# A change to a kernel

A Trainium2 kernel in raw Bass. Each change is traced through the code before it is run; then its result is given, and at the end why.

## The inputs

From the reference program:

~~~python
kernel_name = 'mk_conv_preact_d4_conv_nhwc16_r4_50ad56'
~~~

The reference program's inputs, by name, type and shape:

~~~text
x: float32 [4, 128, 128, 16]
L0_conv_h0: float32 [16, 16, 1, 1]
L0_conv_numerators: float32 [4, 16, 16, 8, 8]
L0_conv_denumerator: float32 [16, 16, 8, 8]
L1_conv_Wq: float32 [8, 8, 16, 4096]
L1_conv_bq: float32 [4096]
L1_conv_Wk: float32 [8, 8, 16, 4096]
L1_conv_bk: float32 [4096]
L1_conv_Wv: float32 [8, 8, 16, 4096]
L1_conv_bv: float32 [4096]
L1_conv_ln_scale: float32 [16]
L1_conv_ln_bias: float32 [16]
L1_conv_Wout: float32 [8, 8, 64, 1024]
L1_conv_bout: float32 [1024]
L2_conv_filters: float32 [3, 3, 16, 16]
L2_conv_bias: float32 [16]
L3_conv_h0: float32 [16, 16, 1, 1]
L3_conv_numerators: float32 [4, 16, 16, 8, 8]
L3_conv_denumerator: float32 [16, 16, 8, 8]
~~~

## The kernel

This version passes the check below. Parts that the changes do not touch are left out, as marked.

~~~python
from contextlib import ExitStack
import numpy as np
import concourse.bass as bass
from concourse import mybir
ALU = mybir.AluOpType
ACT = mybir.ActivationFunctionType
AX = mybir.AxisListType
F32 = mybir.dt.float32
def allocators(nc, ctx, prefix):
    sems = []
    def clear():
        nc.clear_and_free_semaphores(sems)
        nc.all_engine_barrier()
    ctx.callback(clear)
    def sb(name, shape, dt=F32):
        return ctx.enter_context(nc.sbuf_tensor(prefix + name, shape, dt))
    def ps(name, shape):
        return ctx.enter_context(nc.psum_tensor(prefix + name, shape, F32))
    def sem(name):
        sems.append(nc.alloc_semaphore(name=prefix + name))
        return sems[-1]
    return sb, ps, sem
L, FW, B, C = 128, 64, 4, 16
LAGS = 4
HALF = L // 2
ROW = 2 * (HALF + LAGS)
def dft_tables():
# ... lines 28 to 52 left out
    odd = tau * np.outer(n, 2 * s + 1) / (2 * L)
# ... lines 54 to 98 left out
GROUPS = L // 4
# ... lines 100 to 107 left out
def build_filters(nc, io, scratch, const):
    UNITS, PAIRS = 16, 32
# ... lines 110 to 114 left out
    KB, PIECES = L // 8, 8
    with ExitStack() as ctx:
        sb, ps, sem = allocators(nc, ctx, "f_")
# ... lines 118 to 120 left out
        rows = sb("rows", [128, 17, 2, PAIRS])
# ... lines 122 to 134 left out
        raw = early[:, 0:512].rearrange("p (t n) -> p t n", t=8)
# ... lines 136 to 142 left out
        turned, turned_out, edges_set, taps_ready = sem("turned"), sem("turned_out"), sem("edges_set"), sem("taps_ready")
# ... lines 144 to 148 left out
        stored = [sem(f"stored{k}") for k in range(2)]
        block = ctx.enter_context(nc.Block())
# ... lines 151 to 168 left out
        def _(sp):
# ... lines 170 to 182 left out
            def store(pair, jp, piece):
                if piece == 0:
                    sp.wait_ge(far_out, KB * (2 * pair + jp + 1))
                at = slice(GROUPS // PIECES * piece, GROUPS // PIECES * (piece + 1))
                sp.dma_start(scratch["filters"][at, :, pair, jp].rearrange("g p n -> p g n"),
                             stage[:, jp, at].rearrange("p g m k s -> p g (m k s)")).then_inc(stored[jp], 16)
# ... lines 189 to 251 left out
        def _(pe):
# ... lines 253 to 299 left out
        def _(act):
# ... lines 301 to 310 left out
            def rows_out(q, c, bank):
                at = blocks_of(c)
# ... lines 313 to 320 left out
            def slots_out(pair, jp, kb):
                act.wait_ge(far_ready, (2 * pair + jp) * KB + kb + 1)
                if kb == 0 and not (isinstance(pair, int) and pair == 0):
                    act.wait_ge(stored[jp], 16 * PIECES * pair)
                nc.scalar.activation(stage[:, jp, :, :, kb, :], far(slot_bank(kb)).rearrange("p g j (c s) -> p g (j c) s", c=2),
                                     ACT.Copy).then_inc(far_out, 1)
# ... lines 327 to 353 left out
            with act.Fori(1, UNITS // 2 - 1) as pair:
# ... lines 355 to 359 left out
        @block.vector
        def _(dve):
            for t in range(8):
                dve.wait_ge(turned, t + 1)
                layer, ab_, half = t // 4, t // 2 % 2, t % 2
                for h in range(2):
                    op = nc.vector.tensor_copy(
                        taps_ab[0:64, 8 * layer + 4 * h:8 * layer + 4 * h + 4, ab_].rearrange("r u (j i) -> r u j i", i=C)[:, :, :, 8 * half:8 * half + 8],
# ... lines 368 to 374 left out
            for layer in range(2):
                at = slice(8 * layer, 8 * layer + 8)
                nc.vector.tensor_tensor(h0_taps[:, at].rearrange("p q (j i) -> p q j i", i=C),
                                        taps_ab[:, at, 0].rearrange("p q (j i) -> p q j i", i=C),
                                        h0s[:, layer].rearrange("p i (q j) -> p q j i", j=2), ALU.mult).then_inc(edges_set, 1)
            dve.wait_ge(edges_set, 3)
            for layer in range(2):
                at = slice(8 * layer, 8 * layer + 8)
                nc.vector.tensor_tensor(taps_ab[:, at, 1], taps_ab[:, at, 1], h0_taps[:, at], ALU.add).then_inc(taps_ready, 1)
            def products(q, blk):
# ... lines 385 to 388 left out
                if not (isinstance(q, int) and n < DEEP):
                    dve.wait_ge(quot_ready, n + 1 - DEEP)
                nc.vector.tensor_tensor(straight[:, s, 0:f], of_ab(blk, slice(0, 2), 1), den[:, s, 0:f], ALU.mult)
# ... lines 392 to 400 left out
            def lags_rest(q, g):
                dve.wait_ge(lags_high, q * 8 + g + 1)
                split_low(nc.vector, lag_tile(1, g), mid(g % 4).rearrange("p i (k l) -> p i k l", l=LAGS), lag_tile(0, g)).then_inc(lags_low, 1)
            def step(q):
                for blk in range(0, NB, 2):
                    products(q + 1, blk)
                    products(q + 1, blk + 1)
# ... lines 408 to 411 left out
            for blk in range(0, NB, 2):
                products(0, blk)
                products(0, blk + 1)
# ... lines 415 to 420 left out
            with dve.Fori(1, UNITS - 1) as q:
# ... lines 422 to 424 left out
        @block.gpsimd
        def _(pool):
            def magnitude(q, blk):
                n, f, s = q * NB + blk, width(blk), blk % DEEP
                pool.wait_ge(den_ready, n + 1)
                if not (isinstance(q, int) and n < DEEP):
                    pool.wait_ge(rec_ready, n + 1 - DEEP)
                nc.gpsimd.tensor_tensor(mag[:, s, 0:f], sq[:, s, 0:f, 0], sq[:, s, 0:f, 1], ALU.add).then_inc(mag_ready, 1)
            def combine(q, k):
                magnitude(q, 0)
                for blk in range(NB):
                    n, f, s = q * NB + blk, width(blk), blk % DEEP
                    pool.wait_ge(prod_ready, n + 1)
                    for term, op in ((straight, ALU.add), (crossed, ALU.subtract)):
# ... lines 439 to 444 left out
                    if blk == 0 and not (isinstance(q, int) and q < 2):
# ... lines 446 to 450 left out
                pool.wait_ge(quot_ready, (q + 1) * NB)
                nc.gpsimd.tensor_tensor(spec[:, k, 0, :, 0], spec[:, k, 0, :, 0], nyq[:, 1], ALU.subtract)
                nc.gpsimd.tensor_tensor(spec[:, k, 1, :, 0], spec[:, k, 1, :, 0], nyq[:, 0], ALU.add).then_inc(spec_ready, 1)
            combine(0, 0)
            combine(1, 1)
# ... lines 456 to 462 stand in the diff
        average = sb("average", [128, 128])
        fwd_w = sb("fwd_w", [L, 2, 128])
        eps = sb("eps", [128, 1])
        stats = sb("stats", [128, 32, 6])
        dev = sb("dev", [128, 32, 2])
# ... lines 468 to 472 left out
        cols = sb("cols", [L, C, B, L])
        rows = sb("rows", [128, 4, B, 2, HALF + LAGS])
        turn = [ps(f"turn{k}", [128, 4, L]) for k in range(4)]
        freq = [ps(f"freq{k}", [128, B, L]) for k in range(2)]
        tot = ps("tot", [128, 64])
        image_in = [sem(f"image_in{b}") for b in range(B)]
        consts_in, stats_ready, zeroed = sem("consts_in"), sem("stats_ready"), sem("zeroed")
        sum_ready, mean_ready, dev_ready, sq_ready = sem("sum_ready"), sem("mean_ready"), sem("dev_ready"), sem("sq_ready")
# ... lines 481 to 486 stand in the diff
            if source is not None:
                for b in range(B):
                    sp.dma_start(image[:, b], source[b]).then_inc(image_in[b], 16)
            sp.dma_start(ident[:], const["ident"]).then_inc(consts_in, 16)
            sp.dma_start(average[:], const["average"]).then_inc(consts_in, 16)
            sp.dma_start(fwd_w[:], const["fwd_w"]).then_inc(consts_in, 16)
            for u in range(2 * C):
                i, par = u // 2, u % 2
                sp.wait_ge(rows_ready, u + 1)
# ... lines 496 to 501 stand in the diff
        def _(dve):
            dve.memset(eps[:], 1e-5)
            dve.memset(rows[:, :, :, :, 0:LAGS].rearrange("p k b q t -> p (k b q) t"), 0.0).then_inc(zeroed, 1)
            for n in range(32):
                b, g = n // 8, n % 8
                if source is not None and g == 0:
                    dve.wait_ge(image_in[b], 16)
                op = nc.vector.bn_stats(stats[:, n], image[:, b, :, 2 * g:2 * g + 2])
# ... lines 510 to 512 left out
            nc.vector.tensor_reduce(mean[:], tot[:].rearrange("p (n s) -> p n s", s=2), AX.X, ALU.add).then_inc(mean_ready, 1)
# ... lines 514 to 519 left out
            nc.vector.scalar_tensor_tensor(out=spread[:], in0=sample[:, :, :, 2], scalar=1.0 / 128, in1=dev[:],
                                           op0=ALU.mult, op1=ALU.add).then_inc(spread_ready, 1)
            dve.wait_ge(sum_ready, 2)
            nc.vector.tensor_reduce(var[:], tot[:].rearrange("p (n s) -> p n s", s=2), AX.X, ALU.add).then_inc(var_ready, 1)
            dve.wait_ge(std_ready, 1)
            nc.vector.reciprocal(rstd[:], std[:]).then_inc(rstd_ready, 1)
            dve.wait_ge(rstd_ready, 1)
            for i in range(C):
                dve.wait_ge(turn_ready, i + 1)
                for b in range(B):
                    n = 8 * b + i // 2
# ... lines 531 to 536 stand in the diff
            act.wait_ge(zeroed, 1)
            nc.scalar.activation(std[:], var[:], ACT.Sqrt, bias=eps[:, 0:1]).then_inc(std_ready, 1)
            for u in range(2 * C):
                act.wait_ge(freq_ready, u + 1)
# ... lines 541 to 546 stand in the diff
                if i >= 4:
                    pe.wait_ge(cols_ready, i - 3)
                for b in range(B):
                    mm = nc.tensor.transpose(turn[i % 4][:, b], image[:, b, :, i], ident[:])
                mm.then_inc(turn_ready, 1)
            pe.wait_ge(consts_in, 48)
            if source is not None:
                for b in range(B):
                    pe.wait_ge(image_in[b], 16)
            for i in range(4):
                turn_channel(i)
            pe.wait_ge(stats_ready, 1)
            nc.tensor.matmul(tot[:].rearrange("p (n s) -> p n s", s=2), average[:],
                             stats[:].rearrange("p n (s k) -> p n s k", k=3)[:, :, :, 1], start=True, stop=True).then_inc(sum_ready, 1)
            pe.wait_ge(mean_ready, 1)
            pe.wait_ge(spread_ready, 1)
            nc.tensor.matmul(tot[:], average[:], spread[:].rearrange("p n s -> p (n s)"), start=True, stop=True).then_inc(sum_ready, 1)
            for i in range(C):
                pe.wait_ge(cols_ready, i + 1)
                for par in range(2):
                    u = 2 * i + par
                    if u >= 2:
                        pe.wait_ge(rows_ready, u - 1)
# ... lines 570 to 587 stand in the diff
        odd = sb("odd", [128, 2, B, 1 + HALF])
        both = sb("both", [128, 2, B, HALF])
        acc = [[ps(f"acc{k}{phase}", [128, 2 * B, HALF]) for phase in range(3)] for k in range(2)]
# ... lines 591 to 634 stand in the diff
                        piece(sp, RING * n + k, k, m)
        @block.tensor
        def _(pe):
            def product(k, phase):
                for kb in range(NEAR):
                    for s in range(4):
                        rows = total[:, k, B * s:B * s + B] if phase == SUM else shifted[:, k, s, :, phase]
                        mm = nc.tensor.matmul(
                            acc[k % 2][phase][32 * s:32 * s + 32, 0:B, LAGS * kb:HALF],
                            filt[:, k, phase, :, :, 4 * kb + s].rearrange("p j c -> p (j c)"),
                            rows[:, :, 0:HALF - LAGS * kb], start=kb == 0, stop=kb == NEAR - 1)
                    if kb % 4 == 3 or kb == NEAR - 1:
                        mm.then_inc(progress, 1)
            def far_product(k):
                for phase in (EVEN, ODD):
                    for kb in range(NEAR, KB):
                        opens = phase == EVEN and kb == NEAR
                        n, at = HALF - LAGS * kb + opens, 2 * LAGS * (kb - NEAR) + phase
                        for s in range(4):
                            mm = nc.tensor.matmul(
                                direct[k % 2][32 * s:32 * s + 32, :, at:at + 2 * n].rearrange("p b (t q) -> p b q t", q=2),
                                filt[:, k, phase, :, :, 4 * kb + s].rearrange("p j c -> p (j c)"),
                                shifted[:, k, s, :, :, 0:n], start=opens, stop=phase == ODD and kb == KB - 1)
# ... lines 658 to 675 stand in the diff
                for k in range(RING):
# ... lines 677 to 700 stand in the diff
                dve.wait_ge(both_ready, RING * n + k + 1)
                nc.vector.tensor_tensor(out[:, k, :, :, 1], acc_of(k, SUM), both[:, k % 2], ALU.subtract).then_inc(parted, 1)
# ... lines 703 to 761 stand in the diff
    with ExitStack() as ctx:
        sb, ps, sem = allocators(nc, ctx, tag)
        inv_w = sb("inv_w", [128, 2, L])
        prod = sb("prod", [128, QUARTERS, 2, 4, B, L])
        img = [ps(f"img{k}", [128, 4, L]) for k in range(4)]
        consts_in, done, added, out_stored = sem("consts_in"), sem("done"), sem("added"), sem("out_stored")
        prod_in = [sem(f"prod_in{k}") for k in range(QUARTERS)]
        block = ctx.enter_context(nc.Block())
        @block.sync
        def _(sp):
            sp.dma_start(inv_w[:], const["inv_w"]).then_inc(consts_in, 16)
            for quarter in range(QUARTERS):
                for par in range(2):
                    for c in range(2):
                        sp.dma_start(prod[FW * c:FW * (c + 1), quarter, par].rearrange("p j b h -> p j (b h)"),
                                     scratch["products"][FW * par:FW * (par + 1), 4 * quarter:4 * quarter + 4, c]).then_inc(prod_in[quarter], 16)
        @block.tensor
        def _(pe):
            pe.wait_ge(consts_in, 16)
            for u, (quarter, b) in enumerate(UNITS):
                if b == 0:
                    pe.wait_ge(prod_in[quarter], 16 * 4)
                if u >= 4:
                    pe.wait_ge(added, u - 3)
                for j in range(4):
                    for par in range(2):
                        mm = nc.tensor.matmul(img[u % 4][:, j], prod[:, quarter, par, j, b], inv_w[:, par],
                                              start=par == 0, stop=par == 1)
                mm.then_inc(done, 1)
        @block.vector
        def _(dve):
            for u, (quarter, b) in enumerate(UNITS):
                dve.wait_ge(done, u + 1)
                at = image[:, b, :, 4 * quarter:4 * quarter + 4]
                nc.vector.tensor_tensor(at, at, img[u % 4][:].rearrange("p j w -> p w j"), ALU.add).then_inc(added, 1)
        @block.scalar
        def _(act):
            if out_dram is not None:
                for b in range(B):
                    act.wait_ge(added, 4 * (QUARTERS - 1) + b + 1)
                    act.dma_start(out_dram[b], image[:, b]).then_inc(out_stored, 16)
                act.wait_ge(out_stored, 16 * B)
PATCHES = 1024
N = 512
# ... lines 806 to 812 left out
def to_patches(nc, io, image, mean, rstd, raw, x, w, scratch, const, tag):
    with ExitStack() as ctx:
        sb, ps, sem = allocators(nc, ctx, tag)
# ... lines 816 to 819 left out
        ident_in, average_in, turned, moved, stored = (sem(n) for n in ("ident_in", "average_in", "turned", "moved", "stored"))
# ... lines 821 to 825 left out
        block = ctx.enter_context(nc.Block())
        @block.sync
        def _(sp):
            sp.dma_start(ident[:], const["ident"]).then_inc(ident_in, 16)
            sp.dma_start(average[:], const["average_groups"]).then_inc(average_in, 16)
            for k, name in enumerate(("Wq", "Wk")):
                sp.dma_start(raw[:, k], slabs(io[name])[0]).then_inc(next_in[k], 16)
            for half in range(2):
                sp.wait_ge(moved, 8 * half + 8)
                sp.dma_start(scratch["patches"][half], xt[:, :, N * half:N * half + N]).then_inc(stored, 16)
            sp.wait_ge(stored, 32)
        @block.tensor
        def _(pe):
            pe.wait_ge(ident_in, 16)
            for t in range(16):
                if t >= 4:
                    pe.wait_ge(moved, t - 3)
                for k in range(4):
                    b, ww = (4 * t + k) // 16, (4 * t + k) % 16
                    mm = nc.tensor.transpose(turn[t % 4][:, k], image[:, b, 8 * ww:8 * ww + 8, :].rearrange("h s c -> h (s c)"),
                                             ident[:])
                mm.then_inc(turned, 1)
            pe.wait_ge(average_in, 16)
            pe.wait_ge(stats_ready, 8 * B)
            nc.tensor.matmul(tot[:], average[:], sample[:, :, :, 1], start=True, stop=True).then_inc(sum_ready, 1)
            pe.wait_ge(step, 5)
            nc.tensor.matmul(tot[:], average[:], spread[:], start=True, stop=True).then_inc(sum_ready, 1)
        @block.scalar
        def _(act):
            for t in range(16):
                act.wait_ge(turned, t + 1)
                nc.scalar.activation(xt[:, :, 64 * t:64 * t + 64], turn[t % 4][:].rearrange("p k (h r) -> p r (k h)", r=8),
                                     ACT.Copy).then_inc(moved, 1)
            for k in range(2):
                act.wait_ge(next_in[k], 16)
                split_high(nc.scalar, w[k][:, 0], heads_of(raw[:, k], 0)).then_inc(w_high, 1)
            act.wait_ge(step, 6)
            nc.scalar.activation(std[:], var[:], ACT.Sqrt, bias=eps[:, 0:1]).then_inc(std_ready, 1)
            for b in range(2):
                act.wait_ge(scaled, b + 1)
                split_high(nc.scalar, x[:, 0, :, 256 * b:256 * b + 256], xs[:, :, 256 * b:256 * b + 256]).then_inc(x_high, 1)
        @block.gpsimd
        def _(pool):
            for k in range(2):
                pool.wait_ge(w_high, k + 1)
                split_low(nc.gpsimd, w[k][:, 1], heads_of(raw[:, k], 0), w[k][:, 0]).then_inc(w_low, 1)
        @block.vector
        def _(dve):
# ... lines 874 to 879 left out
            nc.vector.tensor_reduce(mean[:], tot[:], AX.X, ALU.add).then_inc(step, 1)
# ... lines 881 to 886 left out
            nc.vector.scalar_tensor_tensor(out=spread[:], in0=sample[:, :, :, 2], scalar=1.0 / 128, in1=dev[:],
                                           op0=ALU.mult, op1=ALU.add).then_inc(step, 1)
            dve.wait_ge(sum_ready, 2)
            nc.vector.tensor_reduce(var[:], tot[:], AX.X, ALU.add).then_inc(step, 1)
# ... lines 891 to 893 left out
            for b in range(2):
                at = slice(256 * b, 256 * b + 256)
                nc.vector.tensor_scalar(xs[:, :, at], xt[:, :, at], mean[:, b:b + 1], rstd[:, b:b + 1],
                                        ALU.subtract, ALU.mult).then_inc(scaled, 1)
            for b in range(2):
                at = slice(256 * b, 256 * b + 256)
                dve.wait_ge(x_high, b + 1)
                split_low(nc.vector, x[:, 1, :, at], xs[:, :, at], x[:, 0, :, at]).then_inc(x_low, 1)
def patch_mixer(nc, io, x, w, mean, rstd, raw, scratch, const, tag):
    STEPS, SPLITS, SLABS, SPILLED, RING = 16, 24, 12, 8, 3
# ... lines 904 to 907 left out
    with ExitStack() as ctx:
        sb, ps, sem = allocators(nc, ctx, tag)
        store = sb("store", [128, 4, 8, N])
        with nc.sbuf_tensor(tag + "sums", [128, 4, N], F32) as sums:
# ... lines 912 to 920 left out
        with nc.sbuf_tensor(tag + "spill", [128, SPILLED, N], F32) as spill:
# ... lines 922 to 945 left out
        out_high, out_low, tile_done, acc_done, summed, stored, rest_in = (sem(n) for n in (
            "out_high", "out_low", "tile_done", "acc_done", "summed", "stored", "rest_in"))
        xs_in, scaled, x_high, x_low = sem("xs_in"), sem("scaled"), sem("x_high"), sem("x_low")
        block = ctx.enter_context(nc.Block())
        @block.sync
        def _(sp):
# ... lines 952 to 1015 left out
        def _(pe):
# ... lines 1017 to 1051 left out
            def step(T):
                first = T % STEPS == 0
# ... lines 1054 to 1140 left out
        def _(act):
# ... lines 1142 to 1157 left out
            def evacuate(T, n, k):
                d, at = T % STEPS // 2, 2 * (T % 2) + k
# ... lines 1160 to 1193 left out
            def shift(half, n):
                v = USE_ORDER[n]
                at = store[:, v % 4, v // 4]
# ... lines 1197 to 1281 left out
        def _(dve):
# ... lines 1283 to 1300 left out
            def centre(half, head):
                dve.wait_ge(mean_done, 4 * half + head + 1)
                for i in range(4):
                    at = store[:, head, 2 * i:2 * i + 2]
                    nc.vector.tensor_tensor(at, at, moments[head][:].unsqueeze(1).broadcast_to([128, 2, N]),
                                            ALU.subtract).then_inc(centred, 1)
            def add_squares(half, head, first):
                n = 16 * half + 4 * head + first
                total, one, two = sums[:, head], square[:, n % 2], square[:, (n + 1) % 2]
# ... lines 1310 to 1327 left out
            def use(half, n):
                v = USE_ORDER[n]
                d, head = v // 4, v % 4
                at = store[:, head, d]
# ... lines 1332 to 1344 left out
            for half in range(2):
# ... lines 1346 to 1388 left out
                for j in range(2, 32):
                    split_out(half, j)
                    if half == 0 and j == 8:
                        dve.wait_ge(xs_in, 16)
                        for b in range(2):
                            at = slice(256 * b, 256 * b + 256)
                            nc.vector.tensor_scalar(xs[:, :, at], xs[:, :, at], mean[:, 2 + b:3 + b], rstd[:, 2 + b:3 + b],
                                                    ALU.subtract, ALU.mult).then_inc(scaled, 1)
                    if half == 0 and j == 11:
                        for b in range(2):
                            at = slice(256 * b, 256 * b + 256)
# ... lines 1400 to 1411 left out
        def _(pool):
            def add(T, k):
# ... lines 1414 to 1430 left out
            def normalise(half, n):
                v = USE_ORDER[n]
                at = store[:, v % 4, v // 4]
# ... lines 1434 to 1450 left out
def local_conv(nc, io, image, scratch, const, tag):
    with ExitStack() as ctx:
        sb, ps, sem = allocators(nc, ctx, tag)
# ... lines 1454 to 1467 left out
        acc_done, res_ready, turned, moved = sem("acc_done"), sem("res_ready"), sem("turned"), sem("moved")
# ... lines 1469 to 1472 left out
        block = ctx.enter_context(nc.Block())
        @block.sync
        def _(sp):
            for b in range(B):
                sp.dma_start(xt[:, :, 256 * b:256 * b + 256], scratch["patches"][b // 2][:, :, 256 * (b % 2):256 * (b % 2) + 256]
                             ).then_inc(xt_in[b], 16)
            sp.dma_start(average[:], const["average_groups"]).then_inc(average_in, 16)
            sp.wait_ge(border, 2)
            for b in range(B):
                sp.wait_ge(normed, b + 1)
                for dy in range(3):
                    for side in range(2):
                        rows = padded[16 * 7:128] if side == 0 else padded[0:16]
                        sp.dma_start(edge[32 * dy + 16 * side:32 * dy + 16 * side + 16, b],
                                     rows[:, b, 2 * side:2 * side + 16, dy:dy + L]).then_inc(edge_in[b], 16)
        @block.gpsimd
        def _(pool):
            pool.memset(band[:], 0.0)
            pool.memset(cross[:], 0.0).then_inc(zeroed, 1)
            pool.memset(padded[:, :, 0:18:17, :], 0.0).then_inc(border, 1)
            pool.wait_ge(border, 1)
            pool.memset(padded[:, :, :, 0:L + 2:L + 1], 0.0).then_inc(border, 1)
        @block.scalar
        def _(act):
            act.wait_ge(zeroed, 1)
            for s in range(8):
                for dx in range(3):
                    at = s + dx - 1
                    if 0 <= at < 8:
                        act.dma_start(band[C * at:C * at + C, :, C * s:C * s + C],
                                      io["filters3"][:, dx].rearrange("y i j -> i y j")).then_inc(w_in, 16)
            for dy in range(3):
                act.dma_start(cross[32 * dy:32 * dy + 16, 0:C], io["filters3"][dy, 0]).then_inc(w_in, 16)
                act.dma_start(cross[32 * dy + 16:32 * dy + 32, 7 * C:8 * C], io["filters3"][dy, 2]).then_inc(w_in, 16)
            act.dma_start(ident[:], const["ident"]).then_inc(ident_in, 16)
            for s in range(8):
                act.dma_start(bias[C * s:C * s + C, :], io["bias3"].rearrange("(c o) -> c o", o=1)).then_inc(bias_in, 16)
            act.wait_ge(step, 6)
            nc.scalar.activation(std[:], var[:], ACT.Sqrt, bias=eps[:, 0:1]).then_inc(std_ready, 1)
            for t in range(16):
                b, w4 = t // 4, t % 4
                act.wait_ge(turned, t + 1)
                nc.scalar.activation(image[:, b, 32 * w4:32 * w4 + 32, :].rearrange("h w c -> h (w c)"),
                                     turn[t % 3][:].rearrange("h a n -> h (a n)"), ACT.Copy).then_inc(moved, 1)
        @block.tensor
        def _(pe):
# ... lines 1519 to 1526 left out
            def turn_tile(t):
# ... lines 1528 to 1532 left out
                mm.then_inc(turned, 1)
# ... lines 1534 to 1547 left out
        @block.vector
        def _(dve):
# ... lines 1550 to 1555 left out
            nc.vector.tensor_reduce(mean[:], tot[:], AX.X, ALU.add).then_inc(step, 1)
# ... lines 1557 to 1562 left out
            nc.vector.scalar_tensor_tensor(out=spread[:], in0=sample[:, :, :, 2], scalar=1.0 / 128, in1=dev[:],
                                           op0=ALU.mult, op1=ALU.add).then_inc(step, 1)
            dve.wait_ge(sum_ready, 2)
            nc.vector.tensor_reduce(var[:], tot[:], AX.X, ALU.add).then_inc(step, 1)
# ... lines 1567 to 1574 left out
            for t in range(16):
                dve.wait_ge(acc_done, t + 1)
                if t >= 3:
                    dve.wait_ge(turned, t - 2)
                nc.vector.scalar_tensor_tensor(
                    out=res[:, t % 3].rearrange("p w (h r) -> p (w h) r", r=8), in0=acc[t % 3][:].rearrange("p w (h r) -> p (w h) r", r=8),
                    scalar=bias[:, 0:1], in1=xt[:, :, 64 * t:64 * t + 64].rearrange("p r n -> p n r"),
                    op0=ALU.add, op1=ALU.add).then_inc(res_ready, 1)
def build(nc, io, const, out):
    scratch = {
        "filters": nc.dram_tensor("filters_dram", (GROUPS, 128, 8, 2, 256), F32, kind="Internal").ap(),
        "spectrum": nc.dram_tensor("spectrum_dram", (2, C, L, B * ROW), F32, kind="Internal").ap(),
        "products": nc.dram_tensor("products_dram", (L, C, 2, B * L), F32, kind="Internal").ap(),
        "patches": nc.dram_tensor("patches_dram", (2, 128, 8, N), F32, kind="Internal").ap(),
    }
    build_filters(nc, io, scratch, const)
# ... lines 1591 to 1598 stand in the diff
                    to_patches(nc, io, image, mean, rstd, raw, x, (w0, w1), scratch, const, "tp_")
# ... lines 1600 to 1608 stand in the diff
    "L1_conv_Wq": "Wq", "L1_conv_bq": "bq", "L1_conv_Wk": "Wk", "L1_conv_bk": "bk", "L1_conv_Wv": "Wv", "L1_conv_bv": "bv",
    "L1_conv_ln_scale": "ln_scale", "L1_conv_ln_bias": "ln_bias", "L1_conv_Wout": "Wout", "L1_conv_bout": "bout",
    "L2_conv_filters": "filters3", "L2_conv_bias": "bias3",
    "L3_conv_h0": "h01", "L3_conv_numerators": "num1", "L3_conv_denumerator": "den1",
}
def kernel(**inputs):
# ... lines 1615 to 1619 left out
    arrays, io, const = {}, {}, {}
    for name, short in INPUTS.items():
        a = _np.ascontiguousarray(inputs[name])
        arrays[f"in_{name}"] = a
        io[short] = nc.dram_tensor(f"in_{name}", a.shape, _mybir.dt.from_np(a.dtype), kind="ExternalInput").ap()
    for layer in range(2):
        io[f"num{layer}"] = io[f"num{layer}"][0]
    for name, table in {**dft_tables(), **patch_tables()}.items():
        a = _np.ascontiguousarray(table.astype(_np.float32))
        arrays[f"const_{name}"] = a
        const[name] = nc.dram_tensor(f"const_{name}", a.shape, _mybir.dt.float32, kind="ExternalInput").ap()
    out = nc.dram_tensor("out_dram", (4, 128, 128, 16), _mybir.dt.float32, kind="ExternalOutput").ap()
    build(nc, io, const, out)
    r = _run(nc, [arrays], core_ids=[0])
    return r.results[0]["out_dram"]
~~~

## The check

Each version is built for the chip and then run in the instruction-level simulator with its race detector on. The run must end, and the outputs must be finite and agree with the reference within bounds. A version can fail by a data race, a semaphore race, a deadlock, NaN or inf, wrong values, a read of memory that it has not written, or a refusal by the build. The simulator fills memory that was never written with NaN and refuses most reads of bytes that still belong to an earlier tile.

## Change 1, to the kernel above

~~~diff
--- before.py
+++ after.py
@@ -456,7 +456,26 @@
             with pool.Fori(1, UNITS // 2) as p:
                 combine(2 * p, 0)
                 combine(2 * p + 1, 1)
-def spectrum(nc, image, source, scratch, const, tag):
+KB, RING, NEAR = L // 2 // LAGS, 4, 11
+EVEN, ODD, SUM = range(3)
+EARLY = 2
+def filter_tensor(nc, name):
+    return nc.sbuf_tensor(name, [128, RING, 3, C, 2, 4 * KB], F32)
+def load_filters(eng, filt, scratch, layer, g, k, q):
+    return eng.dma_start(filt[0:64, k, EVEN:SUM, 4 * q:4 * q + 4].rearrange("p h j c n -> p h (j c n)"),
+                         scratch["filters"][g:g + 1, :, 4 * layer + q].rearrange("o (h p) j n -> p (o h) (j n)", h=2))
+def sum_filters(eng, filt, k):
+    even, odd, both = (filt[0:64, k, phase, :, :, 0:4 * NEAR] for phase in range(3))
+    return eng.tensor_tensor(both, even, odd, ALU.add)
+def filters_of(filt, k, phases, lower, column, first):
+    some = filt[64 * lower:64 * lower + 64, k, phases, :, column, 0:4 * (NEAR if phases.start == SUM else KB)]
+    if first:
+        return some.rearrange("p h j (n s) -> p (h j) n s", s=4)[:, :, :, 1:4]
+    return some.rearrange("p h j n -> p (h j) n")
+def lower_columns(eng, filt, k, phases, column, first):
+    return eng.activation(filters_of(filt, k, phases, 1, column, first), filters_of(filt, k, phases, 0, 1 - column, first), ACT.Copy,
+                          scale=1.0 if column else -1.0)
+def spectrum(nc, image, source, layer, filt, scratch, const, tag):
     with ExitStack() as ctx:
         sb, ps, sem = allocators(nc, ctx, tag)
         ident = sb("ident", [128, 128])
@@ -481,6 +500,9 @@
         spread_ready, var_ready, std_ready, rstd_ready = sem("spread_ready"), sem("var_ready"), sem("std_ready"), sem("rstd_ready")
         turn_ready, cols_ready, freq_ready, rows_ready = sem("turn_ready"), sem("cols_ready"), sem("freq_ready"), sem("rows_ready")
         stored = [sem(f"stored{k}") for k in range(4)]
+        TURN_AT = {19: (slice(EVEN, SUM), 0), 22: (slice(EVEN, SUM), 1), 25: (slice(SUM, 3), 0), 28: (slice(SUM, 3), 1)}
+        filt_in = [sem(f"filt_in{k}") for k in range(EARLY)]
+        filt_summed, turned, cleared = sem("filt_summed"), sem("turned"), sem("cleared")
         block = ctx.enter_context(nc.Block())
         @block.sync
         def _(sp):
@@ -496,6 +518,8 @@
                 for part in range(2):
                     sp.dma_start(scratch["spectrum"][part, i, par * FW:(par + 1) * FW],
                                  rows[part * FW:(part + 1) * FW, u % 4].rearrange("p b q t -> p (b q t)")).then_inc(stored[u % 4], 16)
+                if u < 4 * EARLY:
+                    load_filters(sp, filt, scratch, layer, u // 4, u // 4, u % 4).then_inc(filt_in[u // 4], 16)
             for k in range(4):
                 sp.wait_ge(stored[k], 16 * 2 * (2 * C // 4))
         @block.vector
@@ -531,6 +555,20 @@
                     op = nc.vector.tensor_scalar(cols[:, i, b], turn[i % 4][:, b], mean[:, n:n + 1], rstd[:, n:n + 1],
                                                  ALU.subtract, ALU.mult)
                 op.then_inc(cols_ready, 1)
+            dve.wait_ge(filt_in[0], 64)
+            dve.wait_ge(filt_summed, 1)
+            for n, (phases, at) in enumerate(((slice(0, 3), slice(0, 4 * NEAR)), (slice(0, SUM), slice(4 * NEAR, 4 * KB)))):
+                slot = [[filt[64 * lower:64 * lower + 64, 0, phases, :, c, at].rearrange("p h j (n s) -> p (h j) n s", s=4)[:, :, :, 0]
+                         for c in range(2)] for lower in range(2)]
+                nc.vector.tensor_copy(slot[1][1], slot[0][1]).then_inc(cleared, 1)
+                nc.vector.memset(slot[1][0], 0.0)
+                dve.wait_ge(cleared, 2 * n + 1)
+                nc.vector.memset(slot[0][1], 0.0).then_inc(cleared, 1)
+        @block.gpsimd
+        def _(pool):
+            for k in range(EARLY):
+                pool.wait_ge(filt_in[k], 64)
+                sum_filters(nc.gpsimd, filt, k).then_inc(filt_summed, 1)
         @block.scalar
         def _(act):
             act.wait_ge(var_ready, 1)
@@ -541,6 +579,12 @@
                 if u >= 4:
                     act.wait_ge(stored[u % 4], 32 * (u // 4))
                 nc.scalar.activation(rows[:, u % 4, :, :, LAGS:], freq[u % 2][:].rearrange("p b (t q) -> p b q t", q=2), ACT.Copy).then_inc(rows_ready, 1)
+                if u in TURN_AT:
+                    phases, column = TURN_AT[u]
+                    if u == min(TURN_AT):
+                        act.wait_ge(filt_in[0], 64)
+                        act.wait_ge(filt_summed, 1)
+                    lower_columns(nc.scalar, filt, 0, phases, column, True).then_inc(turned, 1)
         @block.tensor
         def _(pe):
             def turn_channel(i):
@@ -570,18 +614,14 @@
                     nc.tensor.matmul(freq[par][:], fwd_w[:, par], cols[:, i], start=True, stop=True).then_inc(freq_ready, 1)
                 if i + 4 < C:
                     turn_channel(i + 4)
-def convolve(nc, layer, spare, scratch, tag):
-    KB, RING = HALF // LAGS, 4
+def convolve(nc, layer, spare, filt, scratch, tag):
     N_BATCHES = GROUPS // RING
     RUN = B * ROW - LAGS
-    NEAR = 11
     FAR_AT, FAR = 2 * LAGS * NEAR, L - 2 * LAGS * NEAR
     POINTS, HALVES_DONE = 11, 6
     SPREAD = (0, 1, 2, 3, 5, 6, 7, 8)
-    EVEN, ODD, SUM = range(3)
     with ExitStack() as ctx:
         sb, ps, sem = allocators(nc, ctx, tag)
-        filt = sb("filt", [128, RING, 3, C, 2, 4 * KB])
         shifted = sb("shifted", [128, RING, 4, B, 2, HALF + LAGS])
         total = spare[:, 0].rearrange("p r n -> p (r n)").rearrange("p (k m t) -> p k m t", k=RING, t=HALF)
         out = spare[:, 1].rearrange("p r n -> p (r n)")[:, 0:RING * B * L].rearrange("p (k b t q) -> p k b t q", k=RING, b=B, q=2)
@@ -591,44 +631,34 @@
         direct = [ps(f"direct{k}", [128, B, FAR + 2]) for k in range(2)]
         filt_in = [sem(f"filt_in{k}") for k in range(RING)]
         rows_in = [sem(f"rows_in{k}") for k in range(RING)]
-        filt_summed, rows_summed, turned, cleared = (sem(n) for n in (
-            "filt_summed", "rows_summed", "turned", "cleared"))
+        filt_summed, rows_summed, turned = (sem(n) for n in ("filt_summed", "rows_summed", "turned"))
         progress, odd_out, both_ready, parted, acc_out = (sem(n) for n in ("progress", "odd_out", "both_ready", "parted", "acc_out"))
         stored = [sem(f"stored{k}") for k in range(RING)]
         block = ctx.enter_context(nc.Block())
         def acc_of(k, phase):
             return acc[k % 2][phase][:, 0:B]
-        def load_filters(eng, g, k, q):
-            eng.dma_start(filt[0:64, k, EVEN:SUM, 4 * q:4 * q + 4].rearrange("p h j c n -> p h (j c n)"),
-                          scratch["filters"][bass.ds(g, 1), :, 4 * layer + q].rearrange("o (h p) j n -> p (o h) (j n)", h=2)
-                          ).then_inc(filt_in[k], 16)
+        def loads_of_filters(n, k):
+            return n + 1 if k >= EARLY else n
         def load_rows(eng, g, k, s):
-            at = scratch["spectrum"].rearrange("c i s n -> (c i) (s n)")[:, bass.ds(4 * B * ROW * g + B * ROW * s, B * ROW)]
+            at = scratch["spectrum"].rearrange("c i s n -> (c i) (s n)")[:, 4 * B * ROW * g + B * ROW * s:4 * B * ROW * g + B * ROW * (s + 1)]
             eng.dma_start(shifted[:, k, s].rearrange("p b q t -> p (b q t)")[:, 0:RUN],
                           bass.AP(tensor=at.tensor, offset=at.offset + 1, ap=[[L * B * ROW, 2 * C], [1, LAGS], [1, RUN]])).then_inc(rows_in[k], 16)
         def piece(eng, g, k, m):
             if m < 4:
-                load_filters(eng, g, k, m)
+                load_filters(eng, filt, scratch, layer, g, k, m).then_inc(filt_in[k], 16)
             else:
                 load_rows(eng, g, k, m - 4)
-        def ahead(n, k):
-            return (n, k + 2) if k < 2 else (n + 1, k - 2)
-        def filters_of(k, phases, lower, column, first):
-            some = filt[64 * lower:64 * lower + 64, k, phases, :, column, 0:4 * (NEAR if phases.start == SUM else KB)]
-            if first:
-                return some.rearrange("p h j (n s) -> p (h j) n s", s=4)[:, :, :, 1:4]
-            return some.rearrange("p h j n -> p (h j) n")
         @block.sync
         def _(sp):
             for k in range(2):
-                for m in range(8):
+                for m in range(4, 8):
                     piece(sp, k, k, m)
             for m in range(8):
                 if m:
                     sp.wait_ge(progress, SPREAD[m])
                 piece(sp, 2, 2, m)
                 piece(sp, 3, 3, m)
-            with sp.Fori(1, N_BATCHES) as n:
+            for n in range(1, N_BATCHES):
                 for k in range(RING):
                     for m in range(8):
                         sp.wait_ge(progress, POINTS * (RING * (n - 1) + k + 1) + SPREAD[m])
@@ -658,18 +688,15 @@
                     mm.then_inc(progress, 1)
             def group(n, k):
                 pe.wait_ge(rows_in[k], 64 * (n + 1))
-                pe.wait_ge(turned, 2 * (RING * n + k) + 1)
-                if isinstance(n, int) and n == 0:
-                    if k == 0:
-                        pe.wait_ge(cleared, 4)
-                    if k >= 2:
-                        pe.wait_ge(acc_out, k - 1)
-                else:
+                if RING * n + k:
+                    pe.wait_ge(turned, 2 * (RING * n + k) - 1)
+                if RING * n + k >= 2:
                     pe.wait_ge(acc_out, RING * n + k - 1)
                 product(k, EVEN)
                 product(k, ODD)
                 far_product(k)
-                pe.wait_ge(turned, 2 * (RING * n + k) + 2)
+                if RING * n + k:
+                    pe.wait_ge(turned, 2 * (RING * n + k))
                 pe.wait_ge(rows_summed, RING * n + k + 1)
                 product(k, SUM)
             for n in range(N_BATCHES):
@@ -677,24 +704,21 @@
                     group(n, k)
         @block.gpsimd
         def _(pool):
-            def sums(n, k):
-                pool.wait_ge(filt_in[k], 64 * (n + 1))
-                even, odd_, both_ = (filt[0:64, k, phase, :, :, 0:4 * NEAR] for phase in range(3))
-                nc.gpsimd.tensor_tensor(both_, even, odd_, ALU.add).then_inc(filt_summed, 1)
-                pool.wait_ge(rows_in[k], 64 * (n + 1))
-                rows = shifted[:, k].rearrange("p s b q t -> p (s b) q t")
-                nc.gpsimd.tensor_tensor(total[:, k], rows[:, :, 0, 0:HALF], rows[:, :, 1, 0:HALF], ALU.add).then_inc(rows_summed, 1)
-            for k in range(RING):
-                sums(0, k)
-            with pool.Fori(1, N_BATCHES) as n:
+            for n in range(N_BATCHES):
                 for k in range(RING):
-                    sums(n, k)
+                    if loads_of_filters(n, k):
+                        pool.wait_ge(filt_in[k], 64 * loads_of_filters(n, k))
+                        sum_filters(nc.gpsimd, filt, k).then_inc(filt_summed, 1)
+                    pool.wait_ge(rows_in[k], 64 * (n + 1))
+                    rows = shifted[:, k].rearrange("p s b q t -> p (s b) q t")
+                    nc.gpsimd.tensor_tensor(total[:, k], rows[:, :, 0, 0:HALF], rows[:, :, 1, 0:HALF], ALU.add).then_inc(rows_summed, 1)
         @block.vector
         def _(dve):
             def drain(n, k):
                 dve.wait_ge(odd_out, RING * n + k + 1)
                 nc.vector.tensor_tensor(both[:, k % 2], acc_of(k, EVEN), odd[:, k % 2, :, 1:], ALU.add).then_inc(both_ready, 1)
-                dve.wait_ge(stored[k], 16 * (n + 1))
+                if n:
+                    dve.wait_ge(stored[k], 16 * n)
                 nc.vector.tensor_tensor(out[:, k, :, :, 0], acc_of(k, EVEN), odd[:, k % 2, :, 0:HALF], ALU.add)
             def finish(n, k):
                 dve.wait_ge(progress, POINTS * (RING * n + k + 1))
@@ -703,59 +727,37 @@
                 late = out[:, k].rearrange("p b t q -> p b (t q)")[:, :, FAR_AT:]
                 dve.wait_ge(parted, RING * n + k + 1)
                 nc.vector.tensor_tensor(late, late, direct[k % 2][:, :, 0:FAR], ALU.add).then_inc(acc_out, 1)
-            def dc_and_nyquist():
-                dve.wait_ge(filt_in[0], 64)
-                dve.wait_ge(filt_summed, 1)
-                for n, (phases, at) in enumerate(((slice(0, 3), slice(0, 4 * NEAR)), (slice(0, SUM), slice(4 * NEAR, 4 * KB)))):
-                    slot = [[filt[64 * lower:64 * lower + 64, 0, phases, :, c, at].rearrange("p h j (n s) -> p (h j) n s", s=4)[:, :, :, 0]
-                             for c in range(2)] for lower in range(2)]
-                    nc.vector.tensor_copy(slot[1][1], slot[0][1]).then_inc(cleared, 1)
-                    nc.vector.memset(slot[1][0], 0.0)
-                    dve.wait_ge(cleared, 2 * n + 1)
-                    nc.vector.memset(slot[0][1], 0.0).then_inc(cleared, 1)
             nc.vector.memset(odd[:, :, :, 0:1], 0.0)
-            dc_and_nyquist()
-            with dve.Fori(0, N_BATCHES - 1) as n:
+            for n in range(N_BATCHES):
                 for k in range(RING):
                     drain(n, k)
                     finish(n, k)
-            for k in range(RING):
-                drain(N_BATCHES - 1, k)
-                finish(N_BATCHES - 1, k)
         @block.scalar
         def _(act):
-            def lower_half(n, k):
-                first = isinstance(n, int) and n == 0 and k == 0
-                act.wait_ge(filt_in[k], 64 * (n + 1))
+            def lower_half(g):
+                n, k = divmod(g, RING)
+                if loads_of_filters(n, k):
+                    act.wait_ge(filt_in[k], 64 * loads_of_filters(n, k))
                 for phases in (slice(EVEN, SUM), slice(SUM, 3)):
-                    if phases.start == SUM:
-                        act.wait_ge(filt_summed, RING * n + k + 1)
-                    nc.scalar.activation(filters_of(k, phases, 1, 0, first), filters_of(k, phases, 0, 1, first), ACT.Copy, scale=-1.0)
-                    nc.scalar.activation(filters_of(k, phases, 1, 1, first), filters_of(k, phases, 0, 0, first),
-                                         ACT.Copy).then_inc(turned, 1)
+                    if phases.start == SUM and g >= EARLY:
+                        act.wait_ge(filt_summed, g + 1 - EARLY)
+                    lower_columns(nc.scalar, filt, k, phases, 0, False)
+                    lower_columns(nc.scalar, filt, k, phases, 1, False).then_inc(turned, 1)
             def move_odd(n, k):
                 act.wait_ge(progress, POINTS * (RING * n + k) + HALVES_DONE)
                 nc.scalar.activation(odd[:, k % 2, :, 1:], acc_of(k, ODD), ACT.Copy).then_inc(odd_out, 1)
             def store(n, k):
                 act.wait_ge(acc_out, RING * n + k + 1)
-                act.dma_start(scratch["products"][bass.ds(4 * (RING * n + k), 4)].rearrange("s j c n -> (s j c) n"),
+                act.dma_start(scratch["products"][4 * (RING * n + k):4 * (RING * n + k) + 4].rearrange("s j c n -> (s j c) n"),
                               out[:, k].rearrange("p b t q -> p (b t q)")).then_inc(stored[k], 16)
+            lower_half(1)
+            for g in range(GROUPS):
+                move_odd(*divmod(g, RING))
+                if g + 2 < GROUPS:
+                    lower_half(g + 2)
+                store(*divmod(g, RING))
             for k in range(RING):
-                act.sem_inc(stored[k], 16)
-            for k in range(2):
-                lower_half(0, k)
-            with act.Fori(0, N_BATCHES - 1) as n:
-                for k in range(RING):
-                    move_odd(n, k)
-                    lower_half(*ahead(n, k))
-                    store(n, k)
-            for k in range(RING):
-                move_odd(N_BATCHES - 1, k)
-                if k < 2:
-                    lower_half(N_BATCHES - 1, k + 2)
-                store(N_BATCHES - 1, k)
-            for k in range(RING):
-                act.wait_ge(stored[k], 16 * (N_BATCHES + 1))
+                act.wait_ge(stored[k], 16 * N_BATCHES)
 def back_to_image(nc, image, out_dram, scratch, const, tag):
     QUARTERS = 4
     UNITS = [(quarter, b) for quarter in range(QUARTERS) for b in range(B)]
@@ -1591,8 +1593,9 @@
     with nc.sbuf_tensor("mean1", [128, B], F32) as mean, nc.sbuf_tensor("rstd1", [128, B], F32) as rstd:
         with nc.sbuf_tensor("raw_weights", [128, 2, 8, 512], F32) as raw:
             with nc.sbuf_tensor("image0", [128, B, L, C], F32) as image:
-                spectrum(nc, image, io["x"], scratch, const, "s0_")
-                convolve(nc, 0, raw, scratch, "c0_")
+                with filter_tensor(nc, "filt0") as filt:
+                    spectrum(nc, image, io["x"], 0, filt, scratch, const, "s0_")
+                    convolve(nc, 0, raw, filt, scratch, "c0_")
                 back_to_image(nc, image, None, scratch, const, "b0_")
             with nc.sbuf_tensor("xn", [128, 2, 8, N], R32) as x:
                 with nc.sbuf_tensor("w0", [128, 2, 8, 2, 128], R32) as w0, nc.sbuf_tensor("w1", [128, 2, 8, 2, 128], R32) as w1:
@@ -1600,9 +1603,10 @@
                     patch_mixer(nc, io, x, (w0, w1), mean, rstd, raw, scratch, const, "m_")
     with nc.sbuf_tensor("image1", [128, B, L, C], F32) as image:
         local_conv(nc, io, image, scratch, const, "l_")
-        spectrum(nc, image, None, scratch, const, "s3_")
-        with nc.sbuf_tensor("spare", [128, 2, 8, 512], F32) as spare:
-            convolve(nc, 1, spare, scratch, "c3_")
+        with filter_tensor(nc, "filt1") as filt:
+            spectrum(nc, image, None, 1, filt, scratch, const, "s3_")
+            with nc.sbuf_tensor("spare", [128, 2, 8, 512], F32) as spare:
+                convolve(nc, 1, spare, filt, scratch, "c3_")
         back_to_image(nc, image, out, scratch, const, "b3_")
 INPUTS = {
     "x": "x", "L0_conv_h0": "h00", "L0_conv_numerators": "num0", "L0_conv_denumerator": "den0",
~~~

### Trace

1. The hunks, in order.
- Module level: `KB, RING, NEAR`, phases and `EARLY = 2` become globals, with helpers `filter_tensor`, `load_filters`, `sum_filters`, `filters_of`, `lower_columns`. `spectrum` gains `layer, filt`.
- `spectrum` semaphores: `TURN_AT`, `filt_in[0..1]`, `filt_summed`, `turned`, `cleared`.
- `spectrum` sync: eight filter loads at u = 0..7.
- `spectrum` vector: the DC/Nyquist work on slot 0. New gpsimd body: two sums.
- `spectrum` scalar: four lower-half copies at u = 19, 22, 25, 28.
- `convolve` head: `filt` comes from the caller; `cleared` goes.
- `convolve` sync: slots 0 and 1 load rows only; loops unroll.
- `convolve` tensor: waits on `turned` shift by 2 and `cleared, 4` goes.
- gpsimd, vector, scalar: counts shift, `dc_and_nyquist()` and the priming `sem_inc` go, `Fori` becomes `range`.
- `build`: `filt` encloses `spectrum` and `convolve`.

2. Space. KB = 128 // 2 // 4 = 16, so `filt` takes 4*3*16*2*64*4 = 98304 bytes. In layer 0's `spectrum`: raw 32768, image 32768, filt 98304, cols 32768, rows 4*4*2*68*4 = 8704, ident 512, average 512, fwd_w 1024, stats 768, dev 256, eps 4, mean1 and rstd1 32. That is 208420. Lines 468 to 472 are left out; the names used from there (`spread` 256, and mean, var, std, rstd at about 128 each) add about 768, giving about 209188. The usable space is 224 KiB less 16 KiB, or about 208 KiB. About 3.6 KB remain for padding. `convolve` holds 32768*2 + 98304 + shifted 34816 + odd 2080 + both 2048 = 202784, as before. Both fit on the printed figures.

3. Early loads. u = 0..3 give g = 0, k = 0, q = u; u = 4..7 give g = 1, k = 1. The source `[g:g+1, :, 4*layer+q]` is (1,128,2,256), turned into (64,2,512); the destination is 64 x 2 x (4*2*64 = 512). Shapes agree. Each `filt_in` reaches 64, which Pool waits for on both.

4. Can `spectrum` deadlock? ACT at u = 19 needs `filt_summed` 1, Pool needs `filt_in[0]` 64, and SP issued the last of those at u = 3, after `rows_ready` 4. DVE's new waits follow its last `cols_ready`. No cycle.

5. Do ACT and DVE collide on slot 0? ACT uses `[:, :, :, 1:4]`; DVE uses `[:, :, :, 0]` of the same groups. Bytes are disjoint. Pool reads all s of EVEN and ODD and writes SUM, and both others wait for `filt_summed, 1`. DVE's own copy then memset on `slot[0][1]` is held by `dve.wait_ge(cleared, 2 * n + 1)`: 1, then 3. The coverage of slot 0 is complete: columns 0 and 1, both phase ranges, in `TURN_AT`, with signs -1 and +1 as before.

6. Final increments in `spectrum` with no wait (`filt_summed` 2, `turned` 4, `cleared` 4): `back_to_image` with `out_dram` None likewise leaves the last `added` unwaited before a clear, so the block's end orders engine work. The filter DMAs are waited for by Pool.

7. Counts in `convolve`. `turned`: lower_half(1) gives 1, 2; lower_half(g) ends at 2g. PE waits 2g - 1 and 2g, and none at g = 0, whose slot is ready. `filt_summed`: first increment is for g = 2, so ACT's g - 1 is right (g = 2 waits 1; g = 31 waits 30). `filt_in[0]` at n = 1 waits 64, `filt_in[2]` at n = 0 waits 64, `filt_in[3]` at n = 7 waits 512; the loads match.

8. Start-up. PE group 0 needs `rows_in[0]` 64 and, for SUM, `rows_summed` 1. SP's loads for slots 2 and 3 wait at most for progress 8, which group 0 reaches before SUM (3 + 3 + 2). ACT's move_odd(0) waits for 6, then lower_half(2) for `filt_in[2]`, needing progress 3. No cycle.

9. Slot reuse. lower_half(g+2) writes the lower half that PE read in group g-2, and move_odd(g)'s progress 11g + 6 covers that. Load g into slot k waits for progress 11*(g-3), the end of group g-4. The acc wait g - 1 for g >= 2 matches the old values. `stored`: batch n waits 16n, the end 16*8 = 128. Without priming the values are consistent.

10. The removed block on the vector queue. Before, `memset(odd[:, :, :, 0:1])` was followed by `dc_and_nyquist()`, whose `cleared` increments come from later DVE instructions and whose `dve.wait_ge(cleared, 1)` therefore also covered the memset. PE also waited for `cleared, 4`. Which wait covers it now?

11. New DVE order: memset of odd column 0, with no increment; `wait_ge(odd_out, 1)`; `both` from `odd[..., 1:]`, incrementing `both_ready`; for n = 0 no `stored` wait; then `out[..., 0]` from `odd[:, 0, :, 0:HALF]`, which reads column 0. `odd_out` 1 comes from ACT after progress 6 from PE group 0, whose waits are `rows_in` (SP) and `rows_summed` (Pool). None descends from DVE. `both_ready` is first awaited in `finish(0, 0)`, after the read.

12. Is queue order enough? The Trainium skill's VectorE page says the DRAIN does not make a same-engine read-after-write safe. It also says that a semaphore or one intervening DVE op removed the stale read in its measurement. Here one op, `both`, intervenes, so stale data on silicon is unlikely, but that is no semaphore order. The printed code waits on its own engine at such pairs: `both_ready`, `parted`, `rstd_ready`, even `border` between overlapping Pool memsets and `cleared` before a memset over bytes just read. That fits a detector that wants an increment and wait within one engine. drain(0, 1) reads `odd[:, 1]` column 0 after `both_ready` 1 and is covered; only the first read is bare.

13. Remaining places. The `both` slot is rewritten by drain(g) after finish(g-1)'s `parted` wait, which covers its reader in g-2. The slice replacing `bass.ds` ends at 128*B*ROW for the last group and `products` at 128: in bounds. Activation forms and dimensions are those used before.

14. Weighing. Space, counts and slot hand-over close. What remains is the memset of `odd` column 0 against the read in drain(0, 0), whose only ordering waits left with `dc_and_nyquist`. The pair is unordered by semaphores on every schedule; values would likely be right, so the forecast is a data race report, with some doubt whether an intervening op on the same queue is accepted.

Verdict before the run: it fails with a data race (chance of passing: 36 in 100).

### Result

The version failed with a data race.

~~~text
RaceCondition: Single-core race (core 0)
READ(c0_odd) without proper synchronization with prior op WRITE(c0_odd) which is DVE instruction #838, but this READ is only synchronized with DVE instructions through #837.
Prior Instruction I-10727 : DVE Memset out=[dt.float32@c0_odd_set:[[520, 128], [65, 8]]] mode=Const constant=0 
Current Instruction I-10730 : DVE TensorTensor out=[dt.float32@raw_weights_set+4096:[[8192, 128], [2, 256]]] in=[dt.float32@c0_acc00_set:[[512, 128], [1, 256]], dt.float32@c0_odd_set:[[520, 128], [65, 4], [1, 64]]] op=AluOpType.add 
~~~

## Trying a fix

Step 11 found it: DVE #838, I-10727, is the memset of `odd` column 0; I-10730 is the `out[..., 0]` add in `drain(0, 0)`, synchronized only through #837. An intervening op supplies no semaphore order, so the memset needs its own increment and wait.

~~~diff
--- before.py
+++ after.py
@@ -632,5 +632,5 @@
         filt_in = [sem(f"filt_in{k}") for k in range(RING)]
         rows_in = [sem(f"rows_in{k}") for k in range(RING)]
-        filt_summed, rows_summed, turned = (sem(n) for n in ("filt_summed", "rows_summed", "turned"))
+        filt_summed, rows_summed, turned, cleared = (sem(n) for n in ("filt_summed", "rows_summed", "turned", "cleared"))
         progress, odd_out, both_ready, parted, acc_out = (sem(n) for n in ("progress", "odd_out", "both_ready", "parted", "acc_out"))
         stored = [sem(f"stored{k}") for k in range(RING)]
@@ -728,5 +728,6 @@
                 dve.wait_ge(parted, RING * n + k + 1)
                 nc.vector.tensor_tensor(late, late, direct[k % 2][:, :, 0:FAR], ALU.add).then_inc(acc_out, 1)
-            nc.vector.memset(odd[:, :, :, 0:1], 0.0)
+            nc.vector.memset(odd[:, :, :, 0:1], 0.0).then_inc(cleared, 1)
+            dve.wait_ge(cleared, 1)
             for n in range(N_BATCHES):
                 for k in range(RING):
~~~

The memset raises `cleared` to 1 and the vector queue waits for that before any drain, so both slots of `odd` column 0 are ordered before their reads, in both layers. `convolve` had a `cleared` semaphore before the change, so it needs no more of them than then; no space or other count moves. The wait depends on no other engine and cannot deadlock. The remaining risk is a later fault in the unrolled loops or early loads that this report hid. Chance of passing: 88 in 100.

The patched version passed the check.

The run confirms that the ordered memset closes the report and that no other fault lay behind it for the check; the patched version was not run on a chip. The patch cures the fault with a real increment and wait inside the vector queue. It gives up only whatever overlap the memset had with the vector instructions after it, and keeps the whole change. The memset did not strictly need an increment of its own, as the text before the run has it: a wait for `both_ready` 1 before the `out[..., 0]` add in `drain(0, 0)` would also cover it, because that increment comes from a later instruction of the same queue.

## Why change 1 failed

The deciding rule is the one behind the message: on the vector engine, a read needs a wait or an explicit drain that covers the engine's own earlier write. The VectorE page agrees that queue order does not make a read-after-write safe. Before the change, the first `cleared` wait in `dc_and_nyquist()` was met by a later instruction of the same queue and so covered the memset.

On a chip harm is unlikely, though not run: the `both` addition stands between memset and read, and the page measured that one intervening DVE op removes the stale read. That is a measurement, not a guarantee.

The trace in hindsight. The forecast before the run was right, by the right cause. Steps 10 to 12 decided it, and they hold. Recounted: `filt` 98304 bytes, the `convolve` total 202784 (in layer 0 `mean1` and `rstd1` add 32 that step 2 left out there, which changes nothing), the listed `spectrum` total 208420, the `turned` waits 2g - 1 and 2g, the `filt_summed` wait g - 1, and `progress` 6 before `move_odd(0)` all hold.

Step 2 put about 768 bytes on left-out lines, and step 6 rested on likeness to `back_to_image`. The patched version keeps both places and passed, so they are settled for the check. The failing run settled the doubt in step 14 about an intervening op: the checker does not accept it as order.

To carry over. When a block is moved out of an engine's queue, list the earlier writes on that queue that were covered only by waits inside the block or by waits for its increments, whether or not the writes had increments of their own. Then check that each later read or write of those bytes, on any engine, still has a wait, an explicit drain or a block's end that covers them.
